# A change to a kernel

A Trainium2 kernel in raw Bass. Each change is traced through the code before it is run; then its result is given, and at the end why.

## The inputs

From the reference program:

~~~python
kernel_name = 'mk_rec_standalone_d1_rec_r8_1f0f46'
_drawn_inputs = setup_inputs
def setup_inputs(seed: int=0):
    np.random.seed(seed)
    _w = jnp.asarray
    def _rec_inputs():
        import jax
        import jax.numpy as jnp
        _rk = jax.random.key(seed)
        r_hist_items = -0.000161372 + 0.999968 * jax.random.normal(jax.random.fold_in(_rk, 1), (512, 200, 128), jnp.float32)
        r_hist_mask = jax.random.bernoulli(jax.random.fold_in(_rk, 2), 0.5013, (512, 200))
        r_hist_age_hours = jax.random.uniform(jax.random.fold_in(_rk, 3), (512, 200), jnp.float32, 0.0, 168)
        r_hist_popularity = jax.random.uniform(jax.random.fold_in(_rk, 4), (512, 200), jnp.float32, 0.0, 0.999999)
        return (r_hist_items, r_hist_mask, r_hist_age_hours, r_hist_popularity)
    r_hist_items, r_hist_mask, r_hist_age_hours, r_hist_popularity = _rec_inputs()
    def _L0_rec_setup():
        import jax, jax.numpy as jnp
        import numpy as np
        B, T, D = (512, 200, 128)
        K_SHORT = 5
        key = jax.random.key(seed)
        ks = jax.random.split(key, 8)
        hist_items = jax.random.normal(ks[0], (B, T, D), dtype=jnp.float32)
        hist_mask = jax.random.randint(ks[1], (B, T), 0, 2).astype(bool)
        hist_mask = hist_mask.at[:, 0].set(True)
        hist_age_hours = jax.random.uniform(ks[2], (B, T), dtype=jnp.float32) * 168.0
        hist_popularity = jax.random.uniform(ks[3], (B, T), dtype=jnp.float32)
        s = 1.0 / float(np.sqrt(D))
        Wq = jax.random.normal(ks[4], (D, D), dtype=jnp.float32) * s
        Wk = jax.random.normal(ks[5], (D, D), dtype=jnp.float32) * s
        Wv = jax.random.normal(ks[6], (D, D), dtype=jnp.float32) * s
        gate_w = jax.random.normal(ks[7], (1, 2), dtype=jnp.float32) * 0.5
        gate_b = jnp.zeros((1,), dtype=jnp.float32)
        ln_gamma = jnp.ones((D,), dtype=jnp.float32)
        ln_beta = jnp.zeros((D,), dtype=jnp.float32)
        decay_alpha = jnp.asarray(0.05, dtype=jnp.float32)
        return {'hist_items': hist_items, 'hist_mask': hist_mask, 'hist_age_hours': hist_age_hours, 'hist_popularity': hist_popularity, 'Wq': Wq, 'Wk': Wk, 'Wv': Wv, 'gate_w': gate_w, 'gate_b': gate_b, 'ln_gamma': ln_gamma, 'ln_beta': ln_beta, 'decay_alpha': decay_alpha}
    _L0_rec_all = _L0_rec_setup()
    _L0_rec_in = {k: v for k, v in _L0_rec_all.items() if k in ('Wq', 'Wk', 'Wv', 'gate_w', 'gate_b', 'ln_gamma', 'ln_beta', 'decay_alpha')}
    del _L0_rec_all
    return {'r_hist_items': r_hist_items, 'r_hist_mask': r_hist_mask, 'r_hist_age_hours': r_hist_age_hours, 'r_hist_popularity': r_hist_popularity, 'L0_rec_Wq': _L0_rec_in['Wq'], 'L0_rec_Wk': _L0_rec_in['Wk'], 'L0_rec_Wv': _L0_rec_in['Wv'], 'L0_rec_gate_w': _L0_rec_in['gate_w'], 'L0_rec_gate_b': _L0_rec_in['gate_b'], 'L0_rec_ln_gamma': _L0_rec_in['ln_gamma'], 'L0_rec_ln_beta': _L0_rec_in['ln_beta'], 'L0_rec_decay_alpha': _L0_rec_in['decay_alpha']}
def setup_inputs(seed=0):
    import zlib
    import numpy as np
    out = dict(_drawn_inputs(seed))
    spreads = {'L0_rec_ln_gamma': (1.0, 0.2), 'L0_rec_ln_beta': (0.0, 0.1)}
    factors = {'r_hist_popularity': 64.0, 'L0_rec_gate_w': 8.0}
    for name, (base, spread) in spreads.items():
        noise = np.random.default_rng([zlib.crc32(name.encode()), seed]).standard_normal(out[name].shape)
        drawn = base * np.exp(spread * noise) if base else spread * noise
        out[name] = jnp.asarray(drawn.astype(out[name].dtype))
    for name, factor in factors.items():
        out[name] = (out[name] * factor).astype(out[name].dtype)
    return out
~~~

## The kernel

This version passes the check below. Parts that the changes do not touch are left out, as marked.

~~~python
import concourse.bass as bass
from concourse import mybir
from concourse.alu_op_type import AluOpType as ALU
from contextlib import ExitStack
F32 = mybir.dt.float32
U8 = mybir.dt.uint8
I32 = mybir.dt.int32
U32 = mybir.dt.uint32
ACT = mybir.ActivationFunctionType
AX = mybir.AxisListType
NUSER, NITEM, D = 512, 200, 128
P = 128
LAST = 5
PU = 8
ROWS = NITEM // PU
TU = P // PU
NTILE = NUSER // TU
PAIR = 2
NPAIR = NTILE // PAIR
GP = 4
NGROUP = NPAIR // GP
SLOTS = GP * PAIR
PROWS = PAIR * ROWS
CG = 4
# ... lines 25 to 30 stand in the diff
VPROD = 4
# ... lines 32 to 38 stand in the diff
    mask_t = mask.rearrange("u t -> (u t)").rearrange("(g p r) -> p g r", p=P, r=ROWS)
    age_t = age.rearrange("u t -> (u t)").rearrange("(g p r) -> p g r", p=P, r=ROWS)
    mask_n, age_n, pop_n = (a.rearrange("(q u) t -> u q t", u=P) for a in (mask, age, pop))
    ctx = ExitStack()
    with ctx:
        def sb(name, shape, dt=F32):
            return ctx.enter_context(nc.sbuf_tensor(name, shape, dt))
# ... lines 46 to 49 left out
        x = sb("x", [P, SLOTS, ROWS * D])
        wq, wk, wv = sb("wq", [P, D]), sb("wk", [P, D]), sb("wv", [P, D])
        wqk, wv_t = sb("wqk", [P, D]), sb("wv_t", [P, D])
        ident = sb("ident", [P, P])
        ones = sb("ones", [P, 1])
# ... lines 55 to 61 stand in the diff
        mask_f = sb("mask_f", [P, NTILE, ROWS])
        mask_u = sb("mask_u", [P, NGROUP, NITEM], U8)
        age_p = sb("age_p", [P, NTILE * ROWS])
        decay = sb("decay", [P, NTILE * ROWS])
        hide = sb("hide", [P, NTILE * ROWS])
        age_u, pop_u = sb("age_u", [P, NGROUP, NITEM]), sb("pop_u", [P, NGROUP, NITEM])
        pos = sb("pos", [P, NITEM])
        cnt_p = sb("cnt_p", [P, NTILE])
        st = sb("st", [P, 16, NGROUP])
        soft = sb("soft", [P, 8])
        stay_ = sb("stay", [P, NGROUP])
        last = sb("last", [P, 2, NITEM])
        junk_u = sb("junk_u", [P, NITEM])
        junk_v = sb("junk_v", [P, PAIR, DOTS, D])
        first_row = sb("first_row", [P, NGROUP], U32)
        user0 = sb("user0", [P, NGROUP])
        group_row = sb("group_row", [P, 1], U32)
        taken = sb("taken", [P, LAST, D])
        lw = sb("lw", [P, LAST, NGROUP])
        short = sb("short", [P, D])
        mblk = sb("mblk", [P, 2, PAIR, ROWS, TU])
        pblk = sb("pblk", [P, 2, PAIR, ROWS, TU])
# ... lines 84 to 90 stand in the diff
        score = sb("score", [P, 2, PAIR, ROWS])
        kept = sb("kept", [P, PROWS])
        pmax = sb("pmax", [P, PAIR])
        umax = sb("umax", [PAIR, TU])
        nmax = sb("nmax", [PAIR, P])
        nmax_p = sb("nmax_p", [P, PAIR])
        ex = sb("ex", [P, PAIR, ROWS])
        wts = sb("wts", [P, PAIR, ROWS])
        wsum = sb("wsum", [P, GP * PAIR])
        wsum_blk = sb("wsum_blk", [P, GP * PAIR, TU])
        wx = sb("wx", [P, PAIR, 2 * D])
        rden = sb("rden", [P, 1])
        att, att_t = sb("att", [P, D]), sb("att_t", [P, D])
        user = sb("user", [P, D])
        bn = sb("bn", [P, 6])
        mv = sb("mv", [P, 2])
        vare, half, rstd = sb("vare", [P, 1]), sb("half", [P, 1]), sb("rstd", [P, 1])
        y0, y1 = sb("y0", [P, D]), sb("y1", [P, D])
        y = sb("y", [P, NGROUP, D])
        ps_sum = bank("ps_sum0"), bank("ps_sum1")
        ps_chain = bank("ps_chain")
        ps_max = bank("ps_max")
# ... lines 113 to 120 stand in the diff
        pool_setup, dve_setup, act_setup = sem("pool_setup"), sem("dve_setup"), sem("act_setup")
        wqk_done, wqk_ready = sem("wqk_done"), sem("wqk_ready")
        sp_exp_in, sp_exp, sp_ln_in, sp_ln, alpha_ready, decay_exp = (
            sem("sp_exp_in"), sem("sp_exp"), sem("sp_ln_in"), sem("sp_ln"), sem("alpha_ready"), sem("decay_exp"))
# ... lines 125 to 129 left out
        sum_done, sum_copied = sem("sum_done"), sem("sum_copied")
        cnt_ready, cnt_spread, rcnt_rows_ready = sem("cnt_ready"), sem("cnt_spread"), sem("rcnt_rows_ready")
        mean_done, mean_copied = sem("mean_done"), sem("mean_copied")
        query_done, query_ready = sem("query_done"), sem("query_ready")
        vprod_ready, gprod_ready = sem("vprod_ready"), sem("gprod_ready")
        dots_done, vsums_done, gsums_done = sem("dots_done"), sem("vsums_done"), sem("gsums_done")
        kept_ready, pmax_ready, pmax_turned = sem("kept_ready"), sem("pmax_ready"), sem("pmax_turned")
        umax_ready, nmax_ready, nmax_turned = sem("umax_ready"), sem("nmax_ready"), sem("nmax_turned")
        nmax_copied = sem("nmax_copied")
        exp_done, wts_ready, pblk_ready = sem("exp_done"), sem("wts_ready"), sem("pblk_ready")
        wx_done, wx_copied, wx_folded = sem("wx_done"), sem("wx_copied"), sem("wx_folded")
        wsum_ready, den_done, rden_ready, att_ready = (
            sem("wsum_ready"), sem("den_done"), sem("rden_ready"), sem("att_ready"))
        att_turned, att_t_ready, long_done = sem("att_turned"), sem("att_t_ready"), sem("long_done")
# ... lines 144 to 146 left out
        pe_passed, pool_passed, dve_passed = sem("pe_passed"), sem("pool_passed"), sem("dve_passed")
        y_stored = sem("y_stored")
        block = ctx.enter_context(nc.Block())
        def steps(eng, step, last_step, first=0):
            for k in range(first, GP):
                step(0, k)
            with eng.Fori(1, NGROUP) as g:
                for k in range(GP):
                    step(g, k)
            for s in range(NPAIR, last_step + 1):
                step(s // GP, s % GP)
        def has(s, back, n=NPAIR):
            return not isinstance(s, int) or 0 <= s - back < n
# ... lines 160 to 162 left out
        def _(sp):
# ... lines 164 to 171 left out
            def step(g, k):
                s = g * GP + k
                for t in range(PAIR):
                    if has(s, GP):
                        sp.wait_ge(wx_done, (s - GP) * PAIR + t + 1)
                    load(s, k, t)
            sp.dma_start(mask_p[:, :, :], mask_t).then_inc(ld_mask_p, 16)
            for dst, src in ((wq, Wq), (wk, Wk), (wv, Wv)):
                sp.dma_start(dst[:, :], src).then_inc(ld_weights, 16)
            sp.dma_start(mask_u[:, :, :], mask_n).then_inc(ld_mask_u, 16)
            load(0, 0, 0)
            sp.dma_start(gw[:, :], gate_w.broadcast_to([P, 2])).then_inc(ld_small, 16)
            for dst, src in ((da, decay_alpha), (gb, gate_b), (gam, gamma), (bet, beta)):
                sp.dma_start(dst[:, :], src.unsqueeze(0).broadcast_to([P, src.shape[0]])).then_inc(ld_small, 16)
# ... lines 186 to 188 left out
            sp.dma_start(age_p[:, :].rearrange("p (g r) -> p g r", r=ROWS), age_t).then_inc(ld_age_p, 16)
            steps(sp, step, NPAIR - 1, first=1)
            for q in range(NGROUP):
                store(q)
            sp.wait_ge(y_stored, 16 * NGROUP)
        @block.gpsimd
        def _(pool):
            made = [0]
            def link(ins):
                made[0] += 1
                ins.then_inc(pool_setup, 1)
                pool.wait_ge(pool_setup, made[0])
            def select(ap, op, pattern, base, mult, fill):
                link(nc.gpsimd.affine_select(out=ap, in_=ap, compare_op=op, fill=fill, base=base,
                                             pattern=pattern, channel_multiplier=mult))
            def build_mblk(s, k):
                for t in range(PAIR):
# ... lines 206 to 208 left out
                    nc.gpsimd.tensor_tensor(mblk[:, k % 2, t, :, :], own[:, :].unsqueeze(1).broadcast_to([P, ROWS, TU]),
                                            m.unsqueeze(2).broadcast_to([P, ROWS, TU]), ALU.mult).then_inc(mblk_ready, 1)
            def build_pblk(s, k):
                for t in range(PAIR):
                    pool.wait_ge(wts_ready, s * PAIR + t + 1)
                    if has(s, 2):
                        pool.wait_ge(wx_done, (s - 2) * PAIR + t + 1)
                    nc.gpsimd.tensor_tensor(pblk[:, k % 2, t, :, :], own[:, :].unsqueeze(1).broadcast_to([P, ROWS, TU]),
# ... lines 217 to 223 stand in the diff
                for a, b in GCHUNKS:
                    nc.gpsimd.tensor_tensor(gprod[:, t, a * D:b * D].rearrange("p (r d) -> p r d", d=D),
                                            rows((k % GP) * PAIR + t, r0 + a, r0 + b),
                                            query[:, k % 2, t, :].unsqueeze(1).broadcast_to([P, b - a, D]),
                                            ALU.mult).then_inc(gprod_ready, 1)
            def inverse_deviation(q):
                pool.wait_ge(var_ready, q + 1)
                nc.gpsimd.tensor_tensor(rstd[:, :], vare[:, :], half[:, :], ALU.pow).then_inc(rstd_ready, 1)
            link(nc.gpsimd.memset(own[:, :], 1.0))
            select(own[:, :], ALU.is_ge, [[-PU, TU]], 0, 1, 0.0)
            select(own[:, :], ALU.is_ge, [[PU, TU]], PU - 1, -1, 0.0)
            link(nc.gpsimd.memset(ident[:, :], 0.0))
            select(ident[:, :], ALU.not_equal, [[-1, P]], 0, 1, 1.0)
            link(nc.gpsimd.tensor_copy(own_rows[:, :, :], own[:, :].unsqueeze(1).broadcast_to([P, CG * 2, TU])))
            pool.wait_ge(mask_ready, 1)
            build_mblk(0, 0)
# ... lines 240 to 248 stand in the diff
                                allow_small_or_imprecise_dtypes=True))
            link(nc.gpsimd.memset(ones[:, :], 1.0))
            link(nc.gpsimd.memset(half[:, :], -0.5))
            def gather(g):
                if has(g, 1):
                    pool.wait_ge(short_part, g * LAST)
                nc.gpsimd.tensor_copy(group_row[:, :], first_row[:, bass.ds(g, 1)]).then_inc(row_copied, 1)
                pool.wait_ge(row_copied, g + 1)
                pool.sem_inc(pool_passed, 1)
                nc.gpsimd.indirect_dma_start(
                    out=taken[:, :, :].rearrange("p i d -> p (i d)"), out_offset=None, in_=items_rows,
                    in_offset=bass.IndirectOffsetOnAxis(ap=group_row[:, :], axis=0)).then_inc(gathered, 16)
            def step(g, k):
# ... lines 262 to 276 stand in the diff
        @block.tensor
        def _(pe):
            def sum_rows(dst, blk, i, k, t, ms=range(NPROD)):
                for m in ms:
                    n = min(2, ROWS - 2 * m)
                    c = 32 * (m % CG)
                    ins = nc.tensor.matmul(dst[c:c + n * TU, 0:n * D],
                                           blk[:, k % 2, t, 2 * m:2 * m + n, :].rearrange("p r u -> p (r u)"),
# ... lines 285 to 296 stand in the diff
                        ins = nc.tensor.matmul(dst, fold[:, rr, 1 - t:3 - t, :].rearrange("p t u -> p (t u)"),
                                               src[:, t, rr * D:(rr + 1) * D], start=(t + rr == 0), stop=(t + rr == 2))
                return ins
            def masked_sums(s, g, k, t, ms=range(NPROD)):
                if ms[0] == 0:
                    pe.wait_ge(x_loaded[k * PAIR + t], g * 16 + 16)
                    pe.wait_ge(mblk_ready, s * PAIR + t + 1)
                    if has(s, 1):
                        pe.wait_ge(sum_copied, (s - 1) * PAIR + t + 1)
# ... lines 306 to 364 stand in the diff
            pe.wait_ge(ld_weights, 48)
            pe.wait_ge(pool_setup, POOL_IDENT)
            nc.tensor.matmul(ps_fin[:, 0:D], wq[:, :], wk[:, :], start=True, stop=True)
            nc.tensor.transpose(ps_fin[:, 128:256], wv[:, :], ident[:, :]).then_inc(wqk_done, 1)
            pe.wait_ge(pool_setup, POOL_CONSTANTS)
            pe.wait_ge(wqk_ready, 2)
            pe.wait_ge(cnt_ready, 1)
            nc.tensor.matmul(ps_fin[:, 0:NTILE], own_rows[:, :, :].rearrange("p c u -> p (c u)"), cnt_p[:, :],
                             start=True, stop=True).then_inc(cnt_spread, 1)
            steps(pe, step, NPAIR + 3)
        @block.scalar
        def _(act):
            def sum_products(s, k, t, which, a, b):
                prod, r0, n = (vprod, DOTS, VPROD) if which == "v" else (gprod, DOTS + VPROD, GPROD)
                if which == "v" and a == 0:
                    act.wait_ge(vprod_ready, s * PAIR + t + 1)
                    if has(s, 2):
                        act.wait_ge(kept_ready, s - 1)
                if which == "g":
                    act.wait_ge(gprod_ready, (s * PAIR + t) * len(GCHUNKS) + (1 if b <= GCHUNKS[0][1] else 2))
                for r in range(a, b):
                    src = prod[:, t, r * D:(r + 1) * D]
                    ins = nc.scalar.activation(src, src, ACT.Copy, accum_out=score[:, k % 2, t, r0 + r:r0 + r + 1])
                if b == n:
# ... lines 389 to 438 stand in the diff
            nc.scalar.activation(soft[:, 3:4], soft[:, 2:3], ACT.Ln).then_inc(sp_ln, 1)
            act.wait_ge(rcnt_rows_ready, 1)
            step(0, 0)
            act.wait_ge(gate_in, 1)
            nc.scalar.activation(st[:, 12:14, :], st[:, 10:12, :], ACT.Exp).then_inc(gate_exp, 1)
# ... lines 444 to 450 stand in the diff
            def link(ins):
                made[0] += 1
                ins.then_inc(dve_setup, 1)
                dve.wait_ge(dve_setup, made[0])
            V = nc.vector
            CNT, LOW, FIRST, DEN, RDEN, SPOP, SAGE, T0, T1, Z, ZNEG, ZABS, EZNEG, EZABS, GATE, GDIV = (
                st[:, n, :] for n in range(16))
            def setup_early():
# ... lines 459 to 462 left out
                link(V.tensor_reduce(CNT, mask_u[:, :, :], AX.X, ALU.add))
                link(V.tensor_scalar(CNT, CNT, 1.0, None, ALU.max))
                link(V.tensor_scalar(LOW, CNT, -float(LAST), None, ALU.add))
                link(V.tensor_scalar(FIRST, LOW, 0.0, None, ALU.max))
                dve.wait_ge(pool_setup, POOL_CONSTANTS)
                V.tensor_tensor(first_row[:, :], FIRST, user0[:, :], ALU.add).then_inc(rows_ready, 1)
                dve.wait_ge(wqk_done, 1)
                V.tensor_scalar(wqk[:, :], ps_fin[:, 0:D], SCALE, None, ALU.mult).then_inc(wqk_ready, 1)
                V.tensor_copy(wv_t[:, :], ps_fin[:, 128:256]).then_inc(wqk_ready, 1)
                dve.wait_ge(cnt_spread, 1)
                link(V.tensor_scalar(cnt_rows[:, :], ps_fin[:, 0:NTILE], 1e-6, None, ALU.add))
                V.reciprocal(rcnt_rows[:, :], cnt_rows[:, :]).then_inc(rcnt_rows_ready, 1)
            def setup_decay():
# ... lines 476 to 481 left out
                link(V.scalar_tensor_tensor(out=soft[:, 4:5], in0=da[:, :], scalar=0.0, in1=soft[:, 3:4],
                                            op0=ALU.max, op1=ALU.add))
                V.tensor_scalar(soft[:, 5:6], soft[:, 4:5], 1e-6, -1.0, ALU.add, ALU.mult).then_inc(alpha_ready, 1)
            def setup_masked_decay():
                dve.wait_ge(mask_ready, 1)
                mp = mask_f[:, :, :].rearrange("p g r -> p (g r)")
                link(V.tensor_scalar(hide[:, :], mp, -1.0, BIG, ALU.add, ALU.mult))
                dve.wait_ge(decay_exp, 1)
                link(V.scalar_tensor_tensor(out=decay[:, :], in0=decay[:, :], scalar=1e-12, in1=mp,
                                            op0=ALU.add, op1=ALU.mult))
# ... lines 492 to 509 left out
            def setup_last_weights():
# ... lines 511 to 516 left out
                for i in range(LAST):
                    link(V.scalar_tensor_tensor(out=lw[:, i, :], in0=FIRST, scalar=float(i), in1=CNT,
                                                op0=ALU.add, op1=ALU.is_lt))
                    link(V.tensor_tensor(lw[:, i, :], lw[:, i, :], GDIV, ALU.mult))
            def short_term(g, i):
                w = lw[:, i, bass.ds(g, 1)]
                if i == 0:
                    dve.wait_ge(gathered, g * 16 + 16)
                    ins = V.tensor_scalar(short[:, :], taken[:, i, :], w, None, ALU.mult)
                else:
                    dve.wait_ge(short_part, g * LAST + i)
                    ins = V.scalar_tensor_tensor(out=short[:, :], in0=taken[:, i, :], scalar=w, in1=short[:, :],
                                                 op0=ALU.mult, op1=ALU.add)
                ins.then_inc(short_part, 1)
            def mask_and_max(s, k):
                dve.wait_ge(vsums_done, s * PAIR + PAIR)
                dve.wait_ge(gsums_done, s * PAIR + PAIR)
                dve.wait_ge(dots_done, s * PAIR + PAIR)
                V.tensor_tensor(kept[:, :], score[:, k % 2, :, :].rearrange("p t r -> p (t r)"),
                                hide[:, bass.ds(s * PROWS, PROWS)], ALU.add).then_inc(kept_ready, 1)
                dve.wait_ge(kept_ready, s + 1)
                V.tensor_reduce(pmax[:, :], kept[:, :].rearrange("p (t r) -> p t r", t=PAIR), AX.X, ALU.max
                                ).then_inc(pmax_ready, 1)
            def user_max(s):
                dve.wait_ge(pmax_turned, s + 1)
                V.tensor_reduce(umax[:, :], ps_max[0:PAIR, 0:P].rearrange("t (u c) -> t u c", c=PU), AX.X, ALU.max
                                ).then_inc(umax_ready, 1)
                dve.wait_ge(umax_ready, s + 1)
                V.tensor_scalar(nmax[:, :].rearrange("t (u c) -> t u c", c=PU),
                                umax[:, :].unsqueeze(2).broadcast_to([PAIR, TU, PU]), -1.0, None, ALU.mult
                                ).then_inc(nmax_ready, 1)
            def weights(s, k):
                dve.wait_ge(exp_done, s + 1)
                if has(s, 1):
                    dve.wait_ge(pblk_ready, s * PAIR)
                for t in range(PAIR):
                    i = (k % GP) * PAIR + t
                    V.scalar_tensor_tensor(out=wts[:, t, :], in0=ex[:, t, :], scalar=1.0,
# ... lines 555 to 561 stand in the diff
                                rows((k % GP) * PAIR + t, DOTS, DOTS + VPROD),
                                query[:, k % 2, t, :].unsqueeze(1).broadcast_to([P, VPROD, D]),
                                ALU.mult).then_inc(vprod_ready, 1)
            def dots(s, k, t, a, b):
                for r in range(a, b):
                    ins = V.scalar_tensor_tensor(out=junk_v[:, t, r, :], in0=x[:, (k % GP) * PAIR + t, r * D:(r + 1) * D],
                                                 scalar=1.0, in1=query[:, k % 2, t, :], op0=ALU.mult, op1=ALU.mult,
                                                 accum_out=score[:, k % 2, t, r:r + 1])
                if a < b == DOTS:
                    ins.then_inc(dots_done, 1)
            def finish_att(g):
                dve.wait_ge(den_done, g)
                V.reciprocal(rden[:, :], ps_fin[:, 0:1]).then_inc(rden_ready, 1)
                dve.wait_ge(rden_ready, g)
                dve.wait_ge(wx_folded, g * GP)
                V.tensor_scalar(att[:, :], ps_group[:, 0:D], rden[:, :], None, ALU.mult).then_inc(att_ready, 1)
            def finish_user(g):
                dve.wait_ge(long_done, g)
                dve.wait_ge(short_part, g * LAST)
                V.scalar_tensor_tensor(out=user[:, :], in0=ps_fin[:, 256:384], scalar=stay_[:, bass.ds(g - 1, 1)],
                                       in1=short[:, :], op0=ALU.mult, op1=ALU.add).then_inc(user_ready, 1)
            def finish_stats(g):
                dve.wait_ge(user_ready, g)
                V.bn_stats(bn[:, :], user[:, :]).then_inc(bn_ready, 1)
            def finish_moments(g):
                dve.wait_ge(bn_ready, g)
                dve.sem_inc(dve_passed, 1)
                V.bn_aggr(mv[:, :], bn[:, :]).then_inc(mv_ready, 1)
            def finish_variance(g):
                dve.wait_ge(mv_ready, g)
                V.tensor_scalar(vare[:, :], mv[:, 1:2], 1e-5, None, ALU.add).then_inc(var_ready, 1)
            def finish_centre(g):
# ... lines 594 to 596 left out
            def finish_scale(g):
                dve.wait_ge(norm_ready, g)
                V.tensor_tensor(y1[:, :], y0[:, :], gam[:, :], ALU.mult).then_inc(scaled_ready, 1)
            def finish_shift(g):
                dve.wait_ge(scaled_ready, g)
                V.tensor_tensor(y[:, bass.ds(g - 1, 1), :].rearrange("p q d -> p (q d)"), y1[:, :], bet[:, :], ALU.add
                                ).then_inc(y_ready, 1)
# ... lines 604 to 660 stand in the diff
def kernel(**inputs):
    import numpy as _np
    import concourse.bacc as _bacc
# ... lines 664 to 672 left out
    out = nc.dram_tensor("out_dram", (NUSER, D), F32, kind="ExternalOutput").ap()
# ... lines 674 to 676 left out
~~~

## The check

Each version is built for the chip and then run in the instruction-level simulator with its race detector on. The run must end, and the outputs must be finite and agree with the reference within bounds. A version can fail by a data race, a semaphore race, a deadlock, NaN or inf, wrong values, a read of memory that it has not written, or a refusal by the build. The simulator fills memory that was never written with NaN and refuses most reads of bytes that still belong to an earlier tile.

## Change 1, to the kernel above

~~~diff
--- before.py
+++ after.py
@@ -25,6 +25,7 @@
 PUSERS = PAIR * TU
 NPROD = (ROWS + 1) // 2
 CUT = NPROD // 2
+CUT_SUMS, CUT_MEAN = 5, 10
 BIG = 3.0e38
 SCALE = float(D) ** -0.5
 DOTS = 14
@@ -32,7 +33,7 @@
 GPROD = ROWS - DOTS - VPROD
 GCHUNKS = ((0, GPROD // 2), (GPROD // 2, GPROD))
 POOL_IDENT = 5
-POOL_CONSTANTS = 17
+POOL_CONSTANTS = 15
 def build(nc, items, mask, age, pop, Wq, Wk, Wv, gate_w, gate_b, gamma, beta, decay_alpha, out):
     items_t = items.rearrange("u t d -> (u t d)").rearrange("(g p n) -> g p n", p=P, n=ROWS * D)
     items_rows = items.rearrange("u t d -> (u t) d")
@@ -55,7 +56,6 @@
         own = sb("own", [P, TU])
         fold = sb("fold", [P, 2, 3, TU])
         own_rows = sb("own_rows", [P, CG * 2, TU])
-        spread = sb("spread", [P, 2, TU, PU])
         gam, bet = sb("gam", [P, D]), sb("bet", [P, D])
         gw, gb, da = sb("gw", [P, 2]), sb("gb", [P, 1]), sb("da", [P, 1])
         mask_p = sb("mask_p", [P, NTILE, ROWS], U8)
@@ -84,7 +84,7 @@
         sums = sb("sums", [P, PAIR, 2 * D])
         cnt_rows = sb("cnt_rows", [P, NTILE])
         rcnt_rows = sb("rcnt_rows", [P, NTILE])
-        mean_p = sb("mean_p", [P, PAIR * P])
+        mean_p = sb("mean_p", [P, PAIR, TU, PU])
         query = sb("query", [P, 2, PAIR, D])
         vprod = sb("vprod", [P, PAIR, VPROD * D])
         gprod = sb("gprod", [P, PAIR, GPROD * D])
@@ -113,8 +113,8 @@
         ps_wx = bank("ps_wx0"), bank("ps_wx1")
         ps_group = bank("ps_group")
         ps_fin = bank("ps_fin")
-        c_mean = ps_chain[:, 256:512]
-        c_query = ps_chain[:, 0:PAIR * D]
+        c_mean = ps_chain[:, 256:256 + TU]
+        c_query = ps_chain[:, 0:D]
         x_loaded = [sem(f"x_loaded{i}") for i in range(SLOTS)]
         ld_weights, ld_mask_p = sem("ld_weights"), sem("ld_mask_p")
         ld_mask_u, ld_age_p, ld_users, ld_small = sem("ld_mask_u"), sem("ld_age_p"), sem("ld_users"), sem("ld_small")
@@ -217,7 +217,7 @@
                                             wts[:, t, :].unsqueeze(2).broadcast_to([P, ROWS, TU]), ALU.mult
                                             ).then_inc(pblk_ready, 1)
             def products(s, k, t):
-                pool.wait_ge(query_ready, s + 1)
+                pool.wait_ge(query_ready, s * PAIR + t + 1)
                 if has(s, 1):
                     pool.wait_ge(gsums_done, (s - 1) * PAIR + t + 1)
                 r0 = DOTS + VPROD
@@ -240,9 +240,6 @@
             link(nc.gpsimd.memset(fold[:, :, :, :].rearrange("p a t u -> p (a t u)"), 0.0))
             for c in range(CG):
                 select(fold[:, :, 1, :], ALU.not_equal, [[-TU, 2], [-1, TU]], -32 * c, 1, 1.0)
-            for rr in range(2):
-                link(nc.gpsimd.tensor_copy(spread[:, rr, :, :], fold[:, rr, 1, :].unsqueeze(2)
-                                           .broadcast_to([P, TU, PU])))
             link(nc.gpsimd.iota(pos[:, :], [[1, NITEM]], base=0, channel_multiplier=0,
                                 allow_small_or_imprecise_dtypes=True))
             link(nc.gpsimd.iota(user0[:, :], [[NITEM * P, NGROUP]], base=0, channel_multiplier=NITEM,
@@ -262,15 +259,16 @@
                 s = g * GP + k
                 if has(s, 0) and has(s, 1):
                     build_mblk(s, k)
-                if k == 1 and has(s, 0):
+                if has(s, 1):
+                    products(s - 1, k - 1, 1)
+                if k == 0 and has(s, 0):
                     gather(g)
-                if has(s, 1):
-                    for t in range(PAIR):
-                        products(s - 1, k - 1, t)
-                if has(s, 2):
-                    build_pblk(s - 2, k)
+                if has(s, 0):
+                    products(s, k, 0)
                 if k == 3 and has(g, 1, NGROUP):
                     inverse_deviation(g - 1)
+                if has(s, 1):
+                    build_pblk(s - 1, k - 1)
             pool.wait_ge(rows_ready, 1)
             steps(pool, step, NPAIR + 3)
             assert made[0] == POOL_CONSTANTS
@@ -285,12 +283,18 @@
                                            x[:, i + t, 2 * m * D:(2 * m + n) * D],
                                            start=(m < CG), stop=(m >= NPROD - CG))
                 return ins
-            def mean_rows(src, t):
+            def make_mean(s, t):
+                pe.wait_ge(sum_copied, s * PAIR + t + 1)
+                if t > 0 or has(s, 1):
+                    pe.wait_ge(query_ready, s * PAIR + t)
                 for rr in range(2):
-                    ins = nc.tensor.matmul(c_mean[:, t * P:(t + 1) * P], src[:, t, rr * D:(rr + 1) * D],
-                                           spread[:, rr, :, :].rearrange("p u c -> p (u c)"),
+                    ins = nc.tensor.matmul(c_mean, sums[:, t, rr * D:(rr + 1) * D], fold[:, rr, 1, :],
                                            start=(rr == 0), stop=(rr == 1))
-                return ins
+                ins.then_inc(mean_done, 1)
+            def make_query(s, t):
+                pe.wait_ge(mean_copied, s * PAIR + t + 1)
+                nc.tensor.matmul(c_query, mean_p[:, t, :, :].rearrange("p u c -> p (u c)"), wqk[:, :],
+                                 start=True, stop=True).then_inc(query_done, 1)
             def fold_rows(dst, src):
                 for t in range(PAIR):
                     for rr in range(2):
@@ -306,59 +310,58 @@
                 ins = sum_rows(ps_sum[t], mblk, k * PAIR, k, t, ms)
                 if ms[-1] == NPROD - 1:
                     ins.then_inc(sum_done, 1)
-            def weighted_sums(s, k, t):
-                pe.wait_ge(pblk_ready, s * PAIR + t + 1)
-                if has(s, 1):
-                    pe.wait_ge(wx_copied, (s - 1) * PAIR + t + 1)
-                sum_rows(ps_wx[t], pblk, (k % GP) * PAIR, k, t).then_inc(wx_done, 1)
+            def weighted_sums(s, k, t, ms=range(NPROD)):
+                if ms[0] == 0:
+                    pe.wait_ge(pblk_ready, s * PAIR + t + 1)
+                    if has(s, 1):
+                        pe.wait_ge(wx_copied, (s - 1) * PAIR + t + 1)
+                ins = sum_rows(ps_wx[t], pblk, (k % GP) * PAIR, k, t, ms)
+                if ms[-1] == NPROD - 1:
+                    ins.then_inc(wx_done, 1)
+            def turn_max(s):
+                pe.wait_ge(pmax_ready, s + 1)
+                if has(s, 1):
+                    pe.wait_ge(exp_done, s)
+                nc.tensor.transpose(ps_max[0:PAIR, 0:P], pmax[:, :], ident[:, :]).then_inc(pmax_turned, 1)
+            def turn_user_max(s):
+                pe.wait_ge(nmax_ready, s + 1)
+                pe.sem_inc(pe_passed, 1)
+                nc.tensor.transpose(ps_max[:, P:P + PAIR], nmax[:, :], ident[0:PAIR, 0:PAIR]).then_inc(nmax_turned, 1)
             def step(g, k):
                 s = g * GP + k
-                if has(s, 0):
-                    masked_sums(s, g, k, 0)
-                if has(s, 2):
-                    pe.wait_ge(pmax_ready, s - 1)
-                    if has(s, 3):
-                        pe.wait_ge(exp_done, s - 2)
-                    nc.tensor.transpose(ps_max[0:PAIR, 0:P], pmax[:, :], ident[:, :]).then_inc(pmax_turned, 1)
-                if has(s, 0):
-                    masked_sums(s, g, k, 1, range(CUT))
-                if has(s, 2):
-                    pe.wait_ge(nmax_ready, s - 1)
-                    pe.sem_inc(pe_passed, 1)
-                    nc.tensor.transpose(ps_max[:, P:P + PAIR], nmax[:, :], ident[0:PAIR, 0:PAIR]).then_inc(nmax_turned, 1)
-                if has(s, 0):
-                    masked_sums(s, g, k, 1, range(CUT, NPROD))
-                if has(s, 3):
-                    pe.wait_ge(wx_copied, (s - 2) * PAIR)
-                    if k == 3 and has(g, 1):
-                        pe.wait_ge(att_ready, g)
-                    c = 32 * ((k - 3) % GP)
-                    fold_rows(ps_group[c:c + PUSERS, 0:D], wx).then_inc(wx_folded, 1)
-                if k == 2 and has(g, 1, NGROUP):
-                    pe.wait_ge(wsum_ready, g)
-                    nc.tensor.matmul(ps_fin[:, 0:1], wsum_blk[:, :, :].rearrange("p t u -> p (t u)"), ones[:, :],
-                                     start=True, stop=True).then_inc(den_done, 1)
-                if k == 3 and has(g, 1, NGROUP):
-                    pe.wait_ge(att_t_ready, g)
-                    nc.tensor.matmul(ps_fin[:, 256:384], att_t[:, :], wv_t[:, :], start=True, stop=True
-                                     ).then_inc(long_done, 1)
-                if has(s, 0):
-                    if has(s, 1):
-                        pe.wait_ge(query_ready, s)
-                    for t in range(PAIR):
-                        pe.wait_ge(sum_copied, s * PAIR + t + 1)
-                        ins = mean_rows(sums, t)
-                    ins.then_inc(mean_done, 1)
-                if has(s, 2):
-                    weighted_sums(s - 2, k - 2, 0)
-                if has(s, 0):
-                    pe.wait_ge(mean_copied, s + 1)
-                    for t in range(PAIR):
-                        ins = nc.tensor.matmul(c_query[:, t * D:(t + 1) * D], mean_p[:, t * P:(t + 1) * P], wqk[:, :],
-                                               start=True, stop=True)
-                    ins.then_inc(query_done, 1)
-                if has(s, 2):
-                    weighted_sums(s - 2, k - 2, 1)
+                for t in range(PAIR):
+                    if has(s, 0):
+                        masked_sums(s, g, k, t, range(CUT))
+                    if t == 1 and has(s, 1):
+                        turn_max(s - 1)
+                    if has(s, 0):
+                        masked_sums(s, g, k, t, range(CUT, NPROD))
+                    if has(s, 2):
+                        weighted_sums(s - 2, k - 2, t, range(CUT_SUMS))
+                    if t == 1 and has(s, 1):
+                        turn_user_max(s - 1)
+                    if has(s, 0):
+                        make_mean(s, t)
+                    if has(s, 2):
+                        weighted_sums(s - 2, k - 2, t, range(CUT_SUMS, CUT_MEAN))
+                    if has(s, 0):
+                        make_query(s, t)
+                    if has(s, 2):
+                        weighted_sums(s - 2, k - 2, t, range(CUT_MEAN, NPROD))
+                    if t == 0 and has(s, 3):
+                        pe.wait_ge(wx_copied, (s - 2) * PAIR)
+                        if k == 3 and has(g, 1):
+                            pe.wait_ge(att_ready, g)
+                        c = 32 * ((k - 3) % GP)
+                        fold_rows(ps_group[c:c + PUSERS, 0:D], wx).then_inc(wx_folded, 1)
+                    if t == 0 and k == 2 and has(g, 1, NGROUP):
+                        pe.wait_ge(wsum_ready, g)
+                        nc.tensor.matmul(ps_fin[:, 0:1], wsum_blk[:, :, :].rearrange("p t u -> p (t u)"), ones[:, :],
+                                         start=True, stop=True).then_inc(den_done, 1)
+                    if t == 0 and k == 3 and has(g, 1, NGROUP):
+                        pe.wait_ge(att_t_ready, g)
+                        nc.tensor.matmul(ps_fin[:, 256:384], att_t[:, :], wv_t[:, :], start=True, stop=True
+                                         ).then_inc(long_done, 1)
                 if k == 2 and has(g, 1, NGROUP):
                     pe.wait_ge(att_ready, g)
                     nc.tensor.transpose(ps_fin[:, 128:256], att[:, :], ident[:, :]).then_inc(att_turned, 1)
@@ -389,50 +392,67 @@
                     ins.then_inc(vsums_done if which == "v" else gsums_done, 1)
             def copy_sums(s, t):
                 act.wait_ge(sum_done, s * PAIR + t + 1)
+                if has(s, 1):
+                    act.wait_ge(mean_done, (s - 1) * PAIR + t + 1)
                 nc.scalar.activation(sums[:, t, :], ps_sum[t][:, 0:2 * D], ACT.Copy,
                                      scale=rcnt_rows[:, bass.ds(s * PAIR + t, 1)]).then_inc(sum_copied, 1)
+            def copy_weighted(s, t):
+                if t == 0 and has(s, 1):
+                    act.wait_ge(wx_folded, s)
+                act.wait_ge(wx_done, s * PAIR + t + 1)
+                nc.scalar.activation(wx[:, t, :], ps_wx[t][:, 0:2 * D], ACT.Copy).then_inc(wx_copied, 1)
+            def copy_mean(s, t):
+                act.wait_ge(mean_done, s * PAIR + t + 1)
+                nc.scalar.activation(mean_p[:, t, :, :], c_mean.unsqueeze(2).broadcast_to([P, TU, PU]), ACT.Copy
+                                     ).then_inc(mean_copied, 1)
+            def copy_query(s, k, t):
+                act.wait_ge(query_done, s * PAIR + t + 1)
+                if has(s, 2):
+                    act.wait_ge(dots_done, (s - 2) * PAIR + t + 1)
+                    act.wait_ge(gprod_ready, ((s - 2) * PAIR + t + 1) * len(GCHUNKS))
+                nc.scalar.activation(query[:, k % 2, t, :], c_query, ACT.Copy).then_inc(query_ready, 1)
+            def exponentials(s):
+                act.wait_ge(nmax_turned, s + 1)
+                nc.scalar.activation(nmax_p[:, :], ps_max[:, P:P + PAIR], ACT.Copy).then_inc(nmax_copied, 1)
+                act.wait_ge(nmax_copied, s + 1)
+                for t in range(PAIR):
+                    ins = nc.scalar.activation(ex[:, t, :], kept[:, t * ROWS:(t + 1) * ROWS], ACT.Exp,
+                                               bias=nmax_p[:, t:t + 1])
+                ins.then_inc(exp_done, 1)
             def step(g, k):
                 s = g * GP + k
-                if has(s, 1):
-                    sum_products(s - 1, k - 1, 0, "v", 0, VPROD)
-                if has(s, 3):
-                    if has(s, 4):
-                        act.wait_ge(wx_folded, s - 3)
-                    for t in range(PAIR):
-                        act.wait_ge(wx_done, (s - 3) * PAIR + t + 1)
-                        nc.scalar.activation(wx[:, t, :], ps_wx[t][:, 0:2 * D], ACT.Copy).then_inc(wx_copied, 1)
-                if has(s, 0):
-                    if has(s, 1):
-                        act.wait_ge(mean_done, s)
-                    copy_sums(s, 0)
-                if has(s, 2):
-                    act.wait_ge(nmax_turned, s - 1)
-                    nc.scalar.activation(nmax_p[:, :], ps_max[:, P:P + PAIR], ACT.Copy).then_inc(nmax_copied, 1)
-                    act.wait_ge(nmax_copied, s - 1)
-                    for t in range(PAIR):
-                        ins = nc.scalar.activation(ex[:, t, :], kept[:, t * ROWS:(t + 1) * ROWS], ACT.Exp,
-                                                   bias=nmax_p[:, t:t + 1])
-                    ins.then_inc(exp_done, 1)
-                if has(s, 0):
-                    copy_sums(s, 1)
+                g0, g1 = GCHUNKS[0][1], GPROD
                 if has(s, 1):
                     sum_products(s - 1, k - 1, 1, "v", 0, VPROD)
                 if has(s, 0):
-                    act.wait_ge(mean_done, s + 1)
-                    nc.scalar.activation(mean_p[:, :], c_mean, ACT.Copy).then_inc(mean_copied, 1)
-                if has(s, 1):
-                    sum_products(s - 1, k - 1, 0, "g", 0, GCHUNKS[0][1])
-                    sum_products(s - 1, k - 1, 0, "g", GCHUNKS[0][1], GPROD)
+                    copy_sums(s, 0)
+                if has(s, 1):
+                    sum_products(s - 1, k - 1, 1, "g", 0, g0 - 1)
                 if has(s, 0):
-                    act.wait_ge(query_done, s + 1)
-                    if has(s, 2):
-                        act.wait_ge(dots_done, (s - 1) * PAIR)
-                        act.wait_ge(gprod_ready, (s - 1) * PAIR * len(GCHUNKS))
-                    nc.scalar.activation(query[:, k % 2, :, :].rearrange("p t d -> p (t d)"), c_query, ACT.Copy
-                                         ).then_inc(query_ready, 1)
-                if has(s, 1):
-                    sum_products(s - 1, k - 1, 1, "g", 0, GCHUNKS[0][1])
-                    sum_products(s - 1, k - 1, 1, "g", GCHUNKS[0][1], GPROD)
+                    copy_mean(s, 0)
+                if has(s, 1):
+                    sum_products(s - 1, k - 1, 1, "g", g0 - 1, g0)
+                    sum_products(s - 1, k - 1, 1, "g", g0, g0 + 1)
+                if has(s, 0):
+                    copy_query(s, k, 0)
+                if has(s, 1):
+                    sum_products(s - 1, k - 1, 1, "g", g0 + 1, g1)
+                if has(s, 2):
+                    copy_weighted(s - 2, 0)
+                if has(s, 0):
+                    sum_products(s, k, 0, "v", 0, VPROD)
+                    copy_sums(s, 1)
+                if has(s, 1):
+                    exponentials(s - 1)
+                if has(s, 0):
+                    sum_products(s, k, 0, "g", 0, 1)
+                    copy_mean(s, 1)
+                    sum_products(s, k, 0, "g", 1, g0)
+                    copy_query(s, k, 1)
+                if has(s, 2):
+                    copy_weighted(s - 2, 1)
+                if has(s, 0):
+                    sum_products(s, k, 0, "g", g0, g1)
             act.wait_ge(sp_exp_in, 1)
             nc.scalar.activation(soft[:, 1:2], soft[:, 0:1], ACT.Exp).then_inc(sp_exp, 1)
             act.wait_ge(sp_ln_in, 1)
@@ -444,7 +464,7 @@
             act.wait_ge(alpha_ready, 1)
             act.wait_ge(ld_age_p, 16)
             nc.scalar.activation(decay[:, :], age_p[:, :], ACT.Exp, scale=soft[:, 5:6]).then_inc(decay_exp, 1)
-            steps(act, step, NPAIR + 2, first=1)
+            steps(act, step, NPAIR + 1, first=1)
         @block.vector
         def _(dve):
             made = [0]
@@ -555,7 +575,7 @@
                                            in1=decay[:, bass.ds(s * PROWS + t * ROWS, ROWS)],
                                            op0=ALU.mult, op1=ALU.mult, accum_out=wsum[:, i:i + 1]).then_inc(wts_ready, 1)
             def products(s, k, t):
-                dve.wait_ge(query_ready, s + 1)
+                dve.wait_ge(query_ready, s * PAIR + t + 1)
                 if has(s, 1):
                     dve.wait_ge(vsums_done, (s - 1) * PAIR + t + 1)
                 V.tensor_tensor(vprod[:, t, :].rearrange("p (r d) -> p r d", d=D),
@@ -604,57 +624,50 @@
             def step(g, k):
                 s = g * GP + k
                 fin = has(g, 1, NGROUP)
-                if has(s, 1):
-                    products(s - 1, k - 1, 0)
+                old, new = has(s, 1), has(s, 0)
+                if old:
                     products(s - 1, k - 1, 1)
-                if has(s, 2):
-                    mask_and_max(s - 2, k)
-                if k == 3 and fin:
-                    dve.wait_ge(att_turned, g)
-                    V.tensor_copy(att_t[:, :], ps_fin[:, 128:256]).then_inc(att_t_ready, 1)
-                if has(s, 1):
-                    dots(s - 1, k - 1, 0, 0, 3)
-                if has(s, 2):
-                    user_max(s - 2)
-                if has(s, 1):
-                    dots(s - 1, k - 1, 0, 3, 10)
-                if has(s, 2):
-                    weights(s - 2, k - 2)
+                for i in range(DOTS):
+                    if old:
+                        dots(s - 1, k - 1, 1, i, i + 1)
+                    if i < LAST and k == 0 and fin:
+                        short_term(g - 1, i)
+                    if i == 4 and k == 2 and fin:
+                        finish_att(g)
+                    if i == 0 and k == 3 and fin:
+                        dve.wait_ge(att_turned, g)
+                        V.tensor_copy(att_t[:, :], ps_fin[:, 128:256]).then_inc(att_t_ready, 1)
+                if new:
+                    products(s, k, 0)
+                    dots(s, k, 0, 0, 2)
+                if old:
+                    mask_and_max(s - 1, k - 1)
+                if new:
+                    dots(s, k, 0, 2, 6)
+                if old:
+                    user_max(s - 1)
                 if k == 1 and fin:
                     dve.wait_ge(wts_ready, (s - 1) * PAIR)
                     V.tensor_tensor(wsum_blk[:, :, :], own[:, :].unsqueeze(1).broadcast_to([P, GP * PAIR, TU]),
                                     wsum[:, :].unsqueeze(2).broadcast_to([P, GP * PAIR, TU]), ALU.mult
                                     ).then_inc(wsum_ready, 1)
-                if k == 0 and fin:
-                    for i in range(LAST):
-                        short_term(g - 1, i)
-                        if has(s, 1):
-                            dots(s - 1, k - 1, 0, 10 + i, min(11 + i, DOTS))
-                elif k == 2 and fin:
-                    finish_att(g)
-                    dots(s - 1, k - 1, 0, 10, DOTS) if has(s, 1) else None
-                elif k == 3 and fin:
-                    for i, part in enumerate((finish_user, finish_stats, finish_moments, finish_variance)):
-                        part(g)
-                        if has(s, 1):
-                            dots(s - 1, k - 1, 0, 10 + i, min(11 + i, DOTS))
-                elif has(s, 1):
-                    dots(s - 1, k - 1, 0, 10, DOTS)
-                if k == 3 and fin:
-                    if has(s, 1):
-                        dots(s - 1, k - 1, 1, 0, DOTS - 6)
-                    for i, part in enumerate((finish_centre, finish_scale, finish_shift)):
-                        part(g)
-                        if has(s, 1):
-                            dots(s - 1, k - 1, 1, DOTS - 6 + 2 * i, DOTS - 4 + 2 * i)
-                elif has(s, 1):
-                    dots(s - 1, k - 1, 1, 0, DOTS)
+                parts = (finish_user, finish_stats, finish_moments, finish_variance, None,
+                         finish_centre, finish_scale, finish_shift) if k == 3 and fin else ()
+                for i in range(6, DOTS):
+                    if i - 6 < len(parts) and parts[i - 6]:
+                        parts[i - 6](g)
+                    if i == 11 and old:
+                        if k == 1 and fin:
+                            dve.wait_ge(wsum_ready, g)
+                        weights(s - 1, k - 1)
+                    if new:
+                        dots(s, k, 0, i, i + 1)
             setup_early()
             setup_decay()
             setup_gate()
             step(0, 0)
+            setup_masked_decay()
             step(0, 1)
-            setup_masked_decay()
             setup_last_weights()
             steps(dve, step, NPAIR + 3, first=2)
     return nc
~~~

### Trace

1. Hunks in order.
   - New constants `CUT_SUMS, CUT_MEAN = 5, 10`; `POOL_CONSTANTS` goes from 17 to 15.
   - `spread` is removed; `mean_p` becomes `[P, PAIR, TU, PU]`.
   - `c_mean` shrinks to 16 columns and `c_query` to 128, both in bank `ps_chain`.
   - Pool: `query_ready` is counted per t; the `spread` copies go; the step is reordered, with `gather` at k 0 and `build_pblk(s - 1, k - 1)`.
   - PE: `make_mean`, `make_query`, split `weighted_sums`, turns one step earlier.
   - ACT: per-t copies, the new order, last step `NPAIR + 1`.
   - DVE: dots of t 0 in the same step and t 1 in the next; `setup_masked_decay` moved ahead of `step(0, 1)`.

2. Constants: NPROD 13, CUT 6, GPROD 7, GCHUNKS (0,3),(3,7), NPAIR 16, TU 16. Pool links: own memset and two selects 3; ident 5; own_rows 6; fold memset 7; four selects 11; two iotas 13; ones 14; half 15. This equals the new 15, and POOL_IDENT stays 5.

3. Is the mean still the same number? `sums` holds user u, row parity rr on partition 32c+16rr+u. The select sets `fold[:, rr, 1, u]` to 1 exactly there. The product of `sums[:, t, rr*D:(rr+1)*D]` with `[128,16]` gives `[D, 16]`. `copy_mean` repeats each column 8 times to `[P,16,8]`, which is what `spread` did inside the matmul. `make_query` takes that as a `[128,128]` stationary operand and gives `[P, D]`. ACT reads PSUM fp32 and writes SBUF fp32, both legal. The values agree, and PE waits for `POOL_CONSTANTS` before reading `fold`.

4. Can PE and ACT meet in `ps_chain`? The Trainium skill's PSUM page makes any two engines in one bank and quadrant collide, even at disjoint columns. `make_mean` waits `query_ready >= s*2+t`: (0,0) has no predecessor, (0,1) waits 1, (5,0) waits 10, (15,1) waits 31, each meaning the preceding query was copied out. `make_query` waits `mean_copied >= s*2+t+1`. ACT reads only after `mean_done` or `query_done`. The bank strictly alternates.

5. Single and double buffers of the chain. `sums[:, t]` is rewritten after `mean_done >= (s-1)*2+t+1`. `mean_p[:, t]` is rewritten after `mean_done(s,t)`, behind `query_ready` of the previous query, hence behind its matmul. `query[:, k%2, t]` waits `dots_done >= (s-2)*2+t+1` and both gprod chunks of (s-2,t). Dots complete in the order (0,0),(0,1),(1,0), so the count names the right pair; DVE's vprod was also consumed by ACT's `vprod_ready` wait. Index k-1 = -1 gives parity 1 and slot pair 3, right for s-1 when k is 0.

6. Do the score and softmax buffers survive the earlier schedule? `mask_and_max(s-1)` waits 2s on the three counters. Splits of g for (s-1,1) are 0-2, 2-3, 3-4, 4-7; for (s,0) they are 0-1, 1-3, 3-7; only b==7 increments. DVE's early dots write parity s, the mask reads parity s-1. ACT's v part waits `kept_ready >= s-1`, and its g part follows on the same queue. `kept`, `pmax`, `nmax` are rewritten after `weights(s-2)` waited `exp_done >= s-1`. `ex` is rewritten only after `nmax_turned >= s`, which follows DVE's `weights(s-2)`. `ps_max` is retaken after `exp_done`. Each hand-over has its wait.

7. Does wsum lose a value? At k 1, s=5: `wsum_blk` waits `wts_ready >= 8`, all of pairs 0..3, then `weights(4)` overwrites slots 0 and 1 behind `wsum_ready >= 1`. At s=17 the wait is 32, given by `weights(15)` in step 16. Slots for k 0 of a group are written only at that group's k 1, so nothing is overwritten early.

8. The weighted path. `build_pblk(s-1)` waits `wts_ready` and `wx_done >= (s-3)*2+t+1`, two pairs back, matching k%2. `weighted_sums(s-2)` reads parity (k-2)%2 and splits into 0-4, 5-9, 10-12; start falls on m 0..3 and stop on m 9..12. The intervening mean and query matmuls write another bank, so the accumulation bits of `ps_wx` stay. `copy_weighted(s-2,0)` waits `wx_folded >= s-2`, i.e. fold of s-3, which PE issues at t 0 of the same step after `wx_copied >= (s-2)*2`.

9. Is there a cycle in a middle step, s=6 (k 2)? DVE: products(5,1), old dots; `finish_att` at i 4 needs `den_done >= 1` and `wx_folded >= 4`. PE at t 0 needs sums, mean and query copies from ACT. ACT's first work needs only vprod(5,1), issued before `finish_att`, and gprod(5,1) from Pool. PE then folds pair 3 and issues the den matmul, since `wsum_ready` came in step 5. DVE proceeds to products(6,0) and `mask_and_max(5)`; PE t 1 turns. ACT reaches `exponentials(5)` after `copy_sums(6,1)`, and PE's `turn_user_max` precedes `make_mean(6,1)`. No ring.

10. s=7 (k 3): the transpose of `att` ended PE step 6, so DVE's copy at i 0 runs; PE's `long_done` matmul follows; `finish_user` at i 6. Variance at i 9 feeds Pool's `inverse_deviation`, placed before `build_pblk(6)`; `finish_centre` is at i 11 before `weights(6)`. Were Pool ordered the other way, this would hang; as printed it does not. Parts 0..7 fit i 6..13. `ps_fin` accesses pass through `att_ready`, `att_t_ready`, `long_done`, and the next `wsum_ready`.

11. `gather(g)` at k 0 waits `short_part >= 5g`; DVE issues these during old dots of step 4g, which need query(4g-1,1) from the previous step and `gathered >= 16g`, issued one group earlier. `taken` and `group_row` are free by then. `gather(0)` sits after `rows_ready`. The last `short_term(3)` runs at s=16.

12. Start-up. `hide` and `decay` are first read in step 1, after the moved `setup_masked_decay`. It waits `decay_exp`, which ACT issues after its `step(0,0)`; that needs vprod(0,0) and gprod(0,0), both issued in the other engines' step 0, and `gate_in`, evidently raised by `setup_gate` (body left out) before `step(0,0)`. The link order among the DVE setups is unchanged.

13. Tail. ACT step 16 does exponentials(15) and wx of 14; step 17 does wx of 15, so ending there is enough. PE step 18 folds 15 and makes den; 19 does long. x slots reload behind `wx_done(s-4)`, which implies every dot of that pair.

14. Weighing: no step left a fault open. The riskiest new access is ACT and PE sharing `ps_chain` per t, closed by `pe.wait_ge(query_ready, s * PAIR + t)` and the `mean_copied` wait. The left-out setup bodies are the residual doubt. The forecast is that it passes.

Verdict before the run: it passes the check (chance of passing: 87 in 100).

### Result

The version passed the check.

## Why change 1 passed

A near version read memory that it had not written, or went out of bounds:

~~~text
RuntimeError: Attempt to read data for sbuf tensor vare (id: 70) accessed memory that's uninitialized
~~~

From that version to this one:

~~~diff
--- before.py
+++ after.py
@@ -258,18 +258,18 @@
             def step(g, k):
                 s = g * GP + k
-                if has(s, 2):
-                    products(s - 2, k - 2, 1)
                 if has(s, 0) and has(s, 1):
                     build_mblk(s, k)
-                if k == 1 and has(s, 0):
+                if has(s, 1):
+                    products(s - 1, k - 1, 1)
+                if k == 0 and has(s, 0):
                     gather(g)
-                if has(s, 1):
-                    products(s - 1, k - 1, 0)
-                if has(s, 2):
-                    build_pblk(s - 2, k - 2)
-                if k == 0 and has(g, 2, NGROUP):
-                    inverse_deviation(g - 2)
+                if has(s, 0):
+                    products(s, k, 0)
+                if k == 3 and has(g, 1, NGROUP):
+                    inverse_deviation(g - 1)
+                if has(s, 1):
+                    build_pblk(s - 1, k - 1)
             pool.wait_ge(rows_ready, 1)
-            steps(pool, step, NPAIR + 4)
+            steps(pool, step, NPAIR + 3)
             assert made[0] == POOL_CONSTANTS
         @block.tensor
@@ -658,4 +658,6 @@
                         parts[i - 6](g)
                     if i == 11 and old:
+                        if k == 1 and fin:
+                            dve.wait_ge(wsum_ready, g)
                         weights(s - 1, k - 1)
                     if new:
~~~

The easiest place to break is a per-group helper called inside `with eng.Fori(1, NGROUP) as g`. There `has` returns true for any `g` that is not an int, so it filters nothing on the looped trips. The look-back must therefore be no larger than the first loop value, 1.

This version keeps that with `if k == 3 and has(g, 1, NGROUP)` and `inverse_deviation(g - 1)`. The looped `g` of 1, 2, 3 gives q of 0, 1, 2, and the tail step 19 gives q 3. The wait `pool.wait_ge(var_ready, q + 1)` is then 1 to 4, matching `finish_variance(g)` in the same steps.

The near version had `if k == 0 and has(g, 2, NGROUP)` and `inverse_deviation(g - 2)`. At looped `g` 1 the guard passes and q is -1. The wait becomes `var_ready` at least 0, which is already met, and `ALU.pow` reads `vare` before `finish_variance(1)` has written it. The message names exactly `vare` as uninitialized. The rule comes from the code of `has` and `steps`; the message confirms the buffer. The `wsum_ready` wait that also differs has no part in this message.

On a chip. No chip run of this version is shown, and a pass in the simulator leaves that open.

The trace in hindsight. The forecast was right. Step 10 decided the place the near run broke: at s=7 it takes g as 1, pairs the variance with `inverse_deviation`, and finds it placed before `build_pblk(6)`. It did not ask what `has` does with a looped `g`, and step 14 named `ps_chain` as the riskiest access instead.



Step 12 guessed that `setup_gate` raises `gate_in`, and step 10's remark about a hang under the other Pool order rests on the left-out body of `finish_centre` and is not run. The pass settles the start-up doubt for the simulator.

To carry over. When a pipelined helper's look-back changes, evaluate its guard with the looped index at the first loop trip: a guard that lets every symbolic index through protects only if the look-back does not exceed the loop's start, or a wait on count 0 lets an unwritten buffer be read.
